# A change to a kernel

A Trainium2 kernel in raw Bass. Each change is traced through the code before it is run; then its result is given, and at the end why.

## The inputs

From the reference program:

~~~python
kernel_name = 'mk_flamingo_gated_d2_seqx_r8_6de8d7'
~~~

The reference program's inputs, by name, type and shape:

~~~text
x: float32 [16, 128, 256]
ctx_2048: float32 [16, 128, 256]
mask_Bx1x2048_fk1: float32 [16, 1, 256]
g_xattn: float32 [2]
g_ffn: float32 [2]
L0_xattn_time_decay: float32 [256]
L0_xattn_time_first: float32 [256]
L0_ffn_gate_w: float32 [704, 256]
L0_ffn_up_w: float32 [704, 256]
L0_ffn_down_w: float32 [256, 704]
L0_ffn_gate_s: float32 [704]
L0_ffn_up_s: float32 [704]
L0_ffn_down_s: float32 [256]
L1_xattn_Wq: float32 [128, 128]
L1_xattn_bq: float32 [128]
L1_xattn_Wk: float32 [128, 128]
L1_xattn_bk: float32 [128]
L1_xattn_Wv: float32 [128, 128]
L1_xattn_bv: float32 [128]
L1_ffn_Wg: float32 [256, 8]
L1_ffn_W1: float32 [8, 256, 352]
L1_ffn_W3: float32 [8, 256, 352]
L1_ffn_W2: float32 [8, 352, 256]
L1_ffn_sw1: float32 [256, 352]
L1_ffn_sw3: float32 [256, 352]
L1_ffn_sw2: float32 [352, 256]
~~~

## The kernel

This version passes the check below. Parts that the changes do not touch are left out, as marked.

~~~python
from contextlib import ExitStack
import concourse.bass as bass
from concourse import mybir
fp32 = mybir.dt.float32
bf16 = mybir.dt.bfloat16
u32 = mybir.dt.uint32
ALU = mybir.AluOpType
ACT = mybir.ActivationFunctionType
AX = mybir.AxisListType
P = 128
B, C = 16, 256
NG, GB = 4, 4
GT = GB * P
INTER = 704
NI = -(-INTER // P)
HEADS, HD = 16, 8
T = 256
NE, EH = 8, 352
NH = -(-EH // P)
CAP = B * P // NE
SLOTS = NE * CAP
NEG = 1000000.0
EPS = 1e-5
STACK = 60
def width(i, n):
    return min(P, n - i * P)
class Chain:
    def __init__(self, eng, sem, start=0):
        self.eng, self.sem, self.start, self.n = eng, sem, start, 0
    def do(self, ins):
        ins.then_inc(self.sem, 1)
        self.n += 1
        return self.n
    def wait(self, n=None):
        self.eng.wait_ge(self.sem, self.start + (self.n if n is None else n))
def flamingo_kernel(nc, x, ctx, mask, g_xattn, g_ffn, time_decay, time_first, gate_wT, up_wT, down_wT,
                    gate_s, up_s, down_s, wqT, bq, wkT, bk, wvT, bv, Wg, W1, W3, W2, sw1, sw3, sw2, out):
    stack_scr = nc.dram_tensor("stack_scr", [B, 2, STACK * HEADS, T], bf16).ap()
# ... lines 39 to 41 left out
    xt = x.rearrange("b p c -> p b c")
    ct = ctx.rearrange("b p c -> p b c")
    ot = out.rearrange("b p c -> p b c")
    with ExitStack() as keep:
# ... lines 46 to 49 left out
        psum = keep.enter_context(nc.psum_tensor("psum", [P, 8 * 512], fp32))
        bank = [psum[:, i * 512:(i + 1) * 512] for i in range(8)]
        X = sb("X", [P, B, C])
        ident = sb("ident", [P, P])
        tg = sb("tg", [P, 4])
        neghalf = sb("neghalf", [P, GB])
        stats = sb("stats", [P, GB, 6])
        mv = sb("mv", [P, GB, 2])
        veps = sb("veps", [P, GB])
# ... lines 59 to 72 left out
        gw = space_w[:, 0:2 * INTER].rearrange("p (h i) -> p h i", h=2)
        uw = space_w[:, 2 * INTER:4 * INTER].rearrange("p (h i) -> p h i", h=2)
        dw = space_w[:, 4 * INTER:].rearrange("p (i c) -> p i c", c=C)
        Z4 = space_w[:, 0:B * (C + 1)].rearrange("p (b c) -> p b c", c=C + 1)
        Z2 = space_a[:, 0, :].rearrange("p (b c) -> p b c", b=GB)
        ZT, TH, H1 = (space_a[:, i, :].rearrange("p (h t) -> p h t", h=2) for i in (1, 2, 3))
# ... lines 79 to 87 left out
        m_z4T = sem("m_z4T")
        m_zt = sem("m_zt")
        s_late = sem("s_late")
# ... lines 91 to 97 stand in the diff
            alone(ch.eng)
            for i in range(n):
                last = ch.do(ch.eng.bn_aggr(mv[:, i, :], stats[:, i, :]))
            ch.wait()
            return ch.eng.tensor_scalar(veps[:, 0:n], mv[:, 0:n, 1], EPS, None, ALU.add)
        def layer_norm_steps(ch, src, dst, n, s_var, s_rstd, nth):
            layer_norm_stats(ch, src, n).then_inc(s_var, 1)
            ch.eng.wait_ge(s_rstd, nth)
            for i in range(n):
                last = ch.eng.tensor_scalar(dst(i), src(i), mv[:, i, 0:1], rstd[:, i:i + 1],
                                            ALU.subtract, ALU.mult)
                if i < n - 1:
                    ch.do(last)
            return last
        LN_STEPS = lambda n: n + n + n - 1
        def power_step(eng, n, s_var, s_rstd, nth):
            eng.wait_ge(s_var, nth)
            eng.tensor_tensor(rstd[:, 0:n], veps[:, 0:n], neghalf[:, 0:n], ALU.pow).then_inc(s_rstd, 1)
# ... lines 116 to 131 left out
        def pool_power4(pool, g):
            pool.wait_ge(m_var, g + 1)
            pool.tensor_tensor(rstd4[:, GB * g:GB * (g + 1)], veps4[:, GB * g:GB * (g + 1)], neghalf[:, :],
                               ALU.pow).then_inc(m_rstd, 1)
# ... lines 136 to 142 left out
        def dve_turn4(dve, g, h, to):
            dve.wait_ge(m_z4T, 2 * g + h + 1)
            dve.tensor_copy(ZT4[:, h, GT * g:GT * (g + 1)], to).then_inc(m_zt, 1)
        with ExitStack() as part:
# ... lines 147 to 149 left out
            def sbw(name, shape, dt=fp32):
                return sb(name, shape, dt, wkv)
            def semp(name):
                return sem(name, part)
            at_one = []
            def primed(name):
                at_one.append(semp(name))
                return at_one[-1]
            hgs = sbp("hgs", [P, NI])
            hgu = sbp("hgu", [P, NI])
            HP = sbp("HP", [P, 8, GT])
            CV = sbw("CV", [P, GB, C])
            dsb = sbw("dsb", [P, C])
            gs = sbw("gs", [P, NI])
            us = sbw("us", [P, NI])
            gates = sbw("gates", [P, 4])
            td = sbw("td", [P, 2])
            tf = sbw("tf", [P, 2])
            tdx = sbw("tdx", [P, 2])
            decay = sbw("decay", [P, 2])
            upos = sbw("upos", [P, 2])
            uneg = sbw("uneg", [P, 2])
            steps01 = sbw("steps01", [P, GB, P])
            DEC = sbw("DEC", [P, 2, GT])
            mrow = sbw("mrow", [B, T])
            mtmp = sbw("mtmp", [B, 3, T])
# ... lines 176 to 181 stand in the diff
            PB = sbw("PB", [P, 2, GB, P])
            SA = sbw("SA", [P, 2, GT])
            SB = sbw("SB", [P, 2, GT])
            NUM = sbw("NUM", [P, 2, GT])
            DEN = sbw("DEN", [P, 2, GT])
            Y = sbw("Y", [P, 2, GT])
            s_ld = semp("s_ld")
            s_wts = semp("s_wts")
            s_x = semp("s_x")
# ... lines 191 to 194 left out
            s_dv0 = semp("s_dv0")
# ... lines 196 to 198 left out
            s_mp = semp("s_mp")
            s_zero = semp("s_zero")
            s_mst = semp("s_mst")
# ... lines 202 to 207 stand in the diff
            s_exp = semp("s_exp")
            s_pab = semp("s_pab")
            s_scan = semp("s_scan")
# ... lines 211 to 219 left out
            s_gu = semp("s_gu")
            s_th = semp("s_th")
            s_h = primed("s_h")
            s_dn = primed("s_dn")
            s_x2 = primed("s_x2")
            WB = [bank[4], bank[5]]
            DB = [bank[6], bank[7]]
            after_wkv = []
            def pe_wkv_in(pe, g, h):
                n = 2 * g + h
                if h == 0:
                    pe.wait_ge(s_z1, g + 1)
                    pe.wait_ge(s_x1, 2 * g)
                pe.wait_ge(s_exp, 2 * n)
                for b in range(GB):
                    last = pe.transpose(WB[0][:, b * P:(b + 1) * P], Z1[:, b, h * P:(h + 1) * P], ident[:])
                last.then_inc(s_kT, 1)
                if h == 0:
                    pe.wait_ge(s_c, 16 * (g + 1))
                pe.wait_ge(s_pab, 2 * n)
                for b in range(GB):
                    last = pe.transpose(WB[1][:, b * P:(b + 1) * P], CV[:, b, h * P:(h + 1) * P], ident[:])
                last.then_inc(s_vT, 1)
            def act_exps(act, g, h):
                act.wait_ge(s_kT, 2 * g + h + 1)
                act.wait_ge(s_y, 2 * g)
                kT = WB[0][:, :].rearrange("p (b t) -> p b t", b=GB)
                act.activation(EB[:, h, :, 1:P], kT[:, :, 1:P], ACT.Exp, bias=uneg[:, h:h + 1]).then_inc(s_exp, 1)
                act.activation(EA[:, h, :, 1:P], kT[:, :, 0:P - 1], ACT.Exp, bias=upos[:, h:h + 1]).then_inc(s_exp, 1)
            def dve_products(dve, g, h):
                n = 2 * g + h
                vT = WB[1][:, :].rearrange("p (b t) -> p b t", b=GB)
                dve.wait_ge(s_vT, 1 + n + 1)
                dve.wait_ge(s_exp, 2 * n + 2)
                dve.wait_ge(s_y, 2 * g)
                dve.tensor_tensor(PA[:, h, :, 1:P], EA[:, h, :, 1:P], vT[:, :, 0:P - 1], ALU.mult).then_inc(s_pab, 1)
                dve.tensor_tensor(PB[:, h, :, :], EB[:, h, :, :], vT, ALU.mult).then_inc(s_pab, 1)
            def dve_scans(dve, g, h):
                n = 2 * g + h
                flat = lambda t: t[:, h, :, :].rearrange("p b t -> p (b t)")
                dve.tensor_tensor_scan(out=SB[:, h, :], data0=DEC[:, h, :], data1=flat(EA), initial=0.0,
                                       op0=ALU.mult, op1=ALU.add).then_inc(s_scan, 1)
                dve.wait_ge(s_pab, 2 * n + 1)
                dve.tensor_tensor_scan(out=SA[:, h, :], data0=DEC[:, h, :], data1=flat(PA), initial=0.0,
                                       op0=ALU.mult, op1=ALU.add).then_inc(s_scan, 1)
            def pool_sums(pool, g, h):
                n = 2 * g + h
                flat = lambda t: t[:, h, :, :].rearrange("p b t -> p (b t)")
                pool.wait_ge(s_scan, 2 * n + 1)
                pool.tensor_tensor(DEN[:, h, :], SB[:, h, :], flat(EB), ALU.add).then_inc(s_den, 1)
                pool.wait_ge(s_scan, 2 * n + 2)
                pool.tensor_tensor(NUM[:, h, :], SA[:, h, :], flat(PB), ALU.add).then_inc(s_num, 1)
            def dve_recip(dve, g, h):
                dve.wait_ge(s_den, 2 * g + h + 1)
                dve.reciprocal(DEN[:, h, :], DEN[:, h, :]).then_inc(s_rec, 1)
            def pool_quot(pool, g, h):
                n = 2 * g + h
                pool.wait_ge(s_rec, n + 1)
                pool.wait_ge(s_num, n + 1)
                pool.wait_ge(s_yT, 2 * g)
                pool.tensor_tensor(Y[:, h, :], NUM[:, h, :], DEN[:, h, :], ALU.mult).then_inc(s_y, 1)
            def pe_wkv_out(pe, g):
                pe.wait_ge(s_y, 2 * g + 2)
                for k in range(2):
                    for b in range(2):
                        for h in range(2):
                            i = 2 * k + b
                            last = pe.transpose(WB[k][:, b * C + h * P:b * C + (h + 1) * P],
                                                Y[:, h, i * P:(i + 1) * P], ident[:])
                    last.then_inc(s_yT, 1)
            def dve_x1(dve, g):
                for k in range(2):
                    dve.wait_ge(s_yT, 2 * g + k + 1)
# ... lines 293 to 310 stand in the diff
                pe.wait_ge(s_h, 1 + NI * g)
                for h in range(2):
                    for b in range(GB):
                        last = pe.transpose(bank[h][:, b * P:(b + 1) * P], Z2[:, b, h * P:(h + 1) * P], ident[:])
                    last.then_inc(s_z2T, 1)
            def act_zt(act, g):
# ... lines 317 to 373 stand in the diff
                    for primed_sem in at_one:
                        sp.sem_inc(primed_sem, 1)
                    def load_x(g):
                        sp.dma_start(X[:, bass.ds(GB * g, GB), :], xt[:, bass.ds(GB * g, GB), :]).then_inc(s_x, 16)
                    def load_ctx(g):
                        sp.dma_start(CV[:, :, :], ct[:, bass.ds(GB * g, GB), :]).then_inc(s_c, 16)
                    small = [(gates[:, 0:2], g_xattn.partition_broadcast(P)), (gates[:, 2:4], g_ffn.partition_broadcast(P)),
# ... lines 381 to 390 stand in the diff
                    with nc.allow_non_contiguous_dma(reason="small vectors"):
                        load_x(0)
                        sp.dma_start(mrow[:], mask).then_inc(s_mask, 16)
                        load_ctx(0)
                        for dst, src in small:
                            sp.dma_start(dst, src).then_inc(s_ld, 16)
                    sp.dma_start(gw[:, :, :], gate_wT.rearrange("(h p) i -> p h i", p=P)).then_inc(s_wts, 16)
# ... lines 398 to 404 stand in the diff
                                     (wsh1[:, :, :], sw1.rearrange("(h p) e -> p h e", p=P)),
                                     (wsh3[:, :, :], sw3.rearrange("(h p) e -> p h e", p=P)),
# ... lines 407 to 415 stand in the diff
                        return stack_scr[:, side, (48 + lo) * HEADS:(48 + hi) * HEADS, :]
                    def same(row, n):
                        return row.unsqueeze(1).broadcast_to([B, n * HEADS, T])
# ... lines 419 to 421 left out
                    rows = [(mask_rows(0, 0, 3), same(mparts[:, 0, 0, :], 3)), (mask_rows(0, 3, 5), same(mparts[:, 0, 1, :], 2)),
# ... lines 423 to 429 left out
                    for dst, src in rows:
                        sp.dma_start(dst, src).then_inc(s_mst, 16)
# ... lines 432 to 435 left out
                    for a in range(N_ZERO):
                        sp.dma_start(cz[a], zeros[:, 0:2 * C]).then_inc(s_zero, 16)
                    sp.wait_ge(s_mst, 16 * N_ROWS)
                    sp.wait_ge(s_zero, 2 * 16 * N_ZERO)
                @block.scalar
                def _(act):
                    act.wait_ge(s_ld, 16 * N_SMALL)
                    act.activation(tg[:], gates[:], ACT.Tanh).then_inc(s_act0, 1)
                    act.activation(tdx[:], td[:], ACT.Exp).then_inc(s_act0, 1)
                    act.wait_ge(s_act0, 2)
                    act.activation(decay[:], tdx[:], ACT.Exp, scale=-1.0).then_inc(s_act0, 1)
                    act.wait_ge(s_dv0, 2)
# ... lines 448 to 460 stand in the diff
                    pool.memset(neghalf[:], -0.5).then_inc(s_pool0, 1)
                    pool.memset(ident[:], 0.0).then_inc(s_pool0, 1)
# ... lines 463 to 468 left out
                    pool.memset(onesb[:], 1.0).then_inc(s_pool0, 1)
                    pool.memset(wgt[:, :, :], 0.0).then_inc(s_pool0, 1)
# ... lines 471 to 489 stand in the diff
                    pe.wait_ge(s_mask, 16)
                    for h in range(2):
                        last = pe.transpose(bank[7][:, h * B:(h + 1) * B], mrow[:, h * P:(h + 1) * P], ident[0:B, 0:B])
                    last.then_inc(s_mT, 1)
# ... lines 494 to 516 stand in the diff
                    def mask_part(r):
                        ch.wait()
# ... lines 519 to 524 left out
                        ch.do(dve.tensor_tensor(mtmp[:, :, :], mtmp[:, :, :], mparts[:, :, r, :], ALU.subtract))
                    mask_part(0)
# ... lines 527 to 538 stand in the diff
                        ch.do(dve.tensor_scalar(DEC[:, h, :], steps01[:, :, :].rearrange("p b t -> p (b t)"),
                                                decay[:, h:h + 1], None, ALU.mult))
                    ch.wait()
                    for h in range(2):
                        dve_products(dve, 0, h)
                        dve_scans(dve, 0, h)
# ... lines 545 to 578 stand in the diff
                def sbp(name, shape, dt=fp32):
                    return sb(name, shape, dt, att)
                def semp(name):
                    return sem(name, att)
                NS = GB
                HALF = HEADS // 2
                QKA = sbp("QKA", [P, NS, 2, HALF, T], bf16)
                VP = sbp("VP", [P, NS, 2, HEADS, 32])
# ... lines 587 to 590 left out
                PARTS = sbp("PARTS", [P, 6, T], bf16)
                VF = sbp("VF", [P, 2, P])
# ... lines 593 to 597 left out
                YA = sbp("YA", [P, 2, P])
# ... lines 599 to 653 left out
                def rows_of(h):
                    lo = 64 * (h // HALF)
# ... lines 656 to 658 left out
                def score(pe, k, n, tt, SBK):
                    rows, h = rows_of(head_of(n))
                    return pe.matmul(SBK[n % 2][:, tt * T:(tt + 1) * T], QKA[rows, k, 0, h, tt * P:(tt + 1) * P],
                                     QKA[rows, k, 1, h, :], start=True, stop=True)
                def score_T(pe, k, i, st, j):
                    rows, h = rows_of(4 * j + i)
# ... lines 665 to 733 left out
                def dve_stats(dve, ch, b, step):
# ... lines 735 to 740 left out
                    else:
                        ch.wait()
                        dve.tensor_scalar(veps[:, 0:1], mv[:, 0:1, 1], EPS, None, ALU.add).then_inc(a_var, 1)
                LN_COUNT = lambda b: 1 if isinstance(b, int) and b < GB else b - 2
                def dve_z3(dve, b):
# ... lines 746 to 749 left out
                    dve.tensor_scalar(Z3[:], xb(b), mv[:, n, 0:1], rstd[:, n:n + 1], ALU.subtract, ALU.mult).then_inc(a_z3, 1)
                def dve_vf(dve, b):
# ... lines 752 to 754 left out
                    dve.tensor_tensor(VF[:, :, :], MISC[:, 0:T].rearrange("p (s c) -> p s c", s=2),
                                      bvb[:, :].unsqueeze(1).broadcast_to([P, 2, P]), ALU.add).then_inc(a_vf, 1)
                def dve_reduce(dve, g, k, n, SBK=SBK):
# ... lines 758 to 761 left out
                    dve.tensor_reduce(MX[:, par, head_of(n), :], SBK[n % 2][:, :].rearrange("p (a s) -> p a s", a=2),
                                      axis=AX.X, op=ALU.max).then_inc(a_red, 1)
# ... lines 764 to 776 left out
                def dve_y(dve, ch, b):
                    ch.wait()
                    for tt in range(2):
                        dst = YA[:, tt, :].rearrange("p (j i d) -> p j i d", j=4, i=4)
                        src = yt[:, tt, 0, :].rearrange("p (j r) -> p j r", j=4)[:, :, 0:27]\
# ... lines 782 to 784 left out
                    dst = YA[:, :, :].rearrange("p t (j i d) -> p t j i d", j=4, i=4)[:, :, :, 3, :]
                    src = yt[:, :, 1, :].rearrange("p t (j r) -> p t j r", j=4)[:, :, :, 0:8]
                    dve.tensor_tensor(dst, src, RD[:, :, :, 3].unsqueeze(3).broadcast_to([P, 2, 4, 8]), ALU.mult)\
                        .then_inc(a_ya, 1)
                def dve_x3(dve, b):
                    dve.wait_ge(a_yo, b + 1)
                    dve.tensor_tensor(xb(b), xb(b), MISC[:, 0:T], ALU.add).then_inc(a_x3, 1)
# ... lines 792 to 794 left out
                def act_qk(act, b):
# ... lines 796 to 798 left out
                    for c in range(2):
                        act.activation(QK[:, c * T:(c + 1) * T], MISC[:, c * T:(c + 1) * T], ACT.Identity,
                                       bias=bqk[:, c:c + 1]).then_inc(a_qk, 1)
# ... lines 802 to 809 left out
                def act_nm(act, b):
# ... lines 811 to 813 left out
                    act.activation(NM[:], MISC[0:2 * HEADS, 0:P], ACT.Copy, scale=-1.0).then_inc(a_nm, 1)
# ... lines 815 to 824 left out
                def pool_masked(pool, g, k):
                    pool.wait_ge(a_qk, 2 * (GB * g + k) + 2)
                    pool.wait_ge(a_cx[k], 32 * (g + 1))
                    pool.tensor_tensor(QK2, QK2, MB[:, k, :].unsqueeze(1).broadcast_to([P, 2, T]), ALU.mult).then_inc(a_masked, 1)
                def pool_rest(pool, b, r):
                    pool.wait_ge(a_part, 2 * b + r + 1)
                    pool.tensor_tensor(QK2 if r == 0 else part_of(2), QK2, part_of(r), ALU.subtract).then_inc(a_rest, 1)
                def pool_vp(pool, g, k):
# ... lines 833 to 836 left out
                    for st in range(2):
                        for i in range(4):
                            lo = 9 * i if i < 3 else 0
                            dst = VP[:, k, st, :, :].rearrange("p (j i) c -> p j i c", i=4)[:, :, i, lo:lo + 8]
                            src = VF[:, st, :].rearrange("p (j i d) -> p j i d", j=4, i=4)[:, :, i, :]
# ... lines 842 to 860 left out
                def sp_ctx(sp, g, k):
                    sp.dma_start(CX[:, k, :], ctx[bass.ds(GB * g + k, 1), :, :].rearrange("b p c -> (b p) c")).then_inc(a_cx[k], 16)
                    sp.dma_start(MB[:, k, :], mask[bass.ds(GB * g + k, 1), :].broadcast_to([P, T])).then_inc(a_cx[k], 16)
                def sp_store(sp, g, k):
# ... lines 865 to 867 left out
                    to = stack_scr[bass.ds(b, 1), :, 0:6 * P, :].rearrange("o q (r c) t -> (o c) q r t", c=P)
                    for side, block, parts in ((0, 0, (0, 3)), (1, 0, (3, 6)), (0, 3, (0, 2)), (1, 3, (4, 6)),
                                               (0, 5, (0, 1)), (1, 5, (5, 6))):
                        lo, hi = parts
                        dst, src = to[:, side, block:block + hi - lo, :], PARTS[:, lo:hi, :]
                        sp.dma_start(dst, src).then_inc(a_scr, 16)
# ... lines 874 to 889 left out
                def sp_max_fill(sp, g, k):
                    sp.wait_ge(a_mscr, 16 * (GB * g + k + 1))
                    alone(sp)
                    for half in range(2):
                        lo = 64 * half + STACK - 3
# ... lines 895 to 901 left out
                def turns(eng, slot, ch, sem_, per_batch):
# ... lines 903 to 906 left out
                    group = lambda g: Chain(eng, sem_, after + per_batch * GB * (g - 1)) if ch else None
# ... lines 908 to 919 left out
                DB = [bank[2], bank[3]]
                G3 = NG - 1
                LN4, TURN4 = 3, 9
                with nc.Block() as block:
                    @block.sync
                    def _(sp):
# ... lines 926 to 953 left out
                        with sp.Fori(0, NG - 2) as g:
                            for k in range(3, 3 + GB):
                                sp_batch(*at(g, 0, k))
                        for b in range(GB * (NG - 2) + 3, B):
# ... lines 958 to 964 stand in the diff
                            act_tanh(act, G3, i)
                            if i == 0:
                                act_part(act, 0, 1)
                            elif i > 1:
# ... lines 969 to 975 left out
                        act.wait_ge(s_dn, 1 + 2 * NG)
# ... lines 977 to 1026 left out
                    def _(pe):
# ... lines 1028 to 1036 left out
                        def pair():
# ... lines 1038 to 1040 left out
                                pe.wait_ge(a_vf, AHEAD_V)
                                pe_mxT(pe, 0, 0)
                            if (b, p) == (1, 3):
# ... lines 1044 to 1050 stand in the diff
                                project(0)
                            if i == 5:
                                pair()
                            pe_gu(pe, G3, i, (1,))
                            if i == 5:
                                pair()
                            if i % 2 == 1:
# ... lines 1058 to 1065 stand in the diff
                        pe.wait_ge(a_red, 2 * HEADS)
                        def slot(_, g, k, p):
                            b = GB * g + k
# ... lines 1069 to 1073 left out
                            elif there(b):
# ... lines 1075 to 1112 left out
                    def _(dve):
# ... lines 1114 to 1124 left out
                        for i in range(NI):
                            if i == NI - 1:
                                reduces(0, 0, 4)
                            dve_h1(dve, fch, G3, i)
                            dve_h(dve, fch, G3, i)
                            if i % 2 == 1:
                                dve_vf(dve, i // 2)
# ... lines 1132 to 1140 stand in the diff
                            b = GB * g + k
                            if p == 0 and there(b, AHEAD_Q):
                                dve_stats(dve, ch, b + AHEAD_Q, 0)
# ... lines 1144 to 1170 left out
        with ExitStack() as part:
            def sbp(name, shape, dt=fp32):
                return sb(name, shape, dt, part)
            def semp(name):
                return sem(name, part)
            at_one = []
            def primed(name):
                at_one.append(semp(name))
# ... lines 1179 to 1203 left out
            TH = sbp("THs", [P, NH, GT])
            H1 = sbp("H1s", [P, NH, GT])
# ... lines 1206 to 1243 left out
            m_gath = [semp(f"m_gath{g}") for g in range(NG)]
# ... lines 1245 to 1247 left out
            with nc.Block() as block:
                @block.sync
                def _(sp):
# ... lines 1251 to 1290 left out
                    for g in range(NG):
                        sp.wait_ge(m_out, GB * g + GB)
                        sp.dma_start(ot[:, GB * g:GB * (g + 1), :], X[:, GB * g:GB * (g + 1), :]).then_inc(m_stored, 16)
                    sp.wait_ge(m_stored, 16 * NG)
                @block.gpsimd
                def _(pool):
# ... lines 1297 to 1302 left out
                    pool.iota(tok[:], pattern=[[P, B]], base=SLOTS, channel_multiplier=1).then_inc(m_pool, 1)
# ... lines 1304 to 1324 left out
                def _(act):
                    def tanh_shared(g, i, first=False):
# ... lines 1327 to 1330 left out
                        act.activation(TH[0:m, i, :], bank[2 * i][0:m, :], ACT.Tanh, scale=0.5).then_inc(m_th, 1)
# ... lines 1332 to 1374 left out
                def _(pe):
# ... lines 1376 to 1465 left out
                    def step(e2, s, last=False):
                        e = 2 * e2 + s
                        ahead = (e2 + (s + 1) // 2, (s + 1) % 2)
# ... lines 1469 to 1480 left out
                def _(dve):
# ... lines 1482 to 1556 left out
                    before = ch.n
# ... lines 1558 to 1588 left out
def kernel(**inputs):
# ... lines 1590 to 1610 left out
    for name, v in laid.items():
        arrays[f"in_{name}"] = _np.ascontiguousarray(v)
        args.append(nc.dram_tensor(f"in_{name}", v.shape, _mybir.dt.from_np(v.dtype), kind="ExternalInput").ap())
    args.append(nc.dram_tensor("out_x", (B, P, C), fp32, kind="ExternalOutput").ap())
# ... lines 1615 to 1617 left out
~~~

## The check

Each version is built for the chip and then run in the instruction-level simulator with its race detector on. The run must end, and the outputs must be finite and agree with the reference within bounds. A version can fail by a data race, a semaphore race, a deadlock, NaN or inf, wrong values, a read of memory that it has not written, or a refusal by the build. The simulator fills memory that was never written with NaN and refuses most reads of bytes that still belong to an earlier tile.

## Change 1, to the kernel above

~~~diff
--- before.py
+++ after.py
@@ -91,7 +91,7 @@
         s_alone = {e: sem(f"s_alone_{e}") for e in ("sp", "dve", "pe", "pool")}
         def alone(eng):
             eng.sem_inc(s_alone[{nc.sync: "sp", nc.vector: "dve", nc.tensor: "pe", nc.gpsimd: "pool"}[eng]], 1)
-        def layer_norm_stats(ch, src, n):
+        def layer_norm_stats(ch, src, n, stats=stats, mv=mv, veps=veps):
             for i in range(n):
                 last = ch.do(ch.eng.bn_stats(stats[:, i, :], src(i)))
             ch.wait(last)
@@ -176,6 +176,12 @@
             mparts = sbw("mparts", [B, 3, 3, T], bf16)
             onesb = sbw("onesb", [B, T], bf16)
             Z1 = sbw("Z1", [P, GB, C])
+            stats1 = sbw("stats1", [P, GB, 6])
+            mv1 = sbw("mv1", [P, GB, 2])
+            veps1 = sbw("veps1", [P, GB])
+            negm1 = sbw("negm1", [P, GB])
+            rstd1 = sbw("rstd1", [P, GB])
+            shift1 = sbw("shift1", [P, GB])
             EA = sbw("EA", [P, 2, GB, P])
             EB = sbw("EB", [P, 2, GB, P])
             PA = sbw("PA", [P, 2, GB, P])
@@ -202,6 +208,10 @@
             s_dvech = semp("s_dvech")
             s_var1 = semp("s_var1")
             s_rstd1 = semp("s_rstd1")
+            s_shift1 = semp("s_shift1")
+            s_gate = semp("s_gate")
+            s_var2 = semp("s_var2")
+            s_rstd2 = semp("s_rstd2")
             s_z1 = semp("s_z1")
             s_kT = semp("s_kT")
             s_vT = primed("s_vT")
@@ -293,18 +303,38 @@
                     xs = X[:, bass.ds(GB * g + 2 * k, 2), :].rearrange("p b c -> p (b c)")
                     dve.scalar_tensor_tensor(out=xs, in0=WB[k][:, :], scalar=tg[:, 0:1], in1=xs,
                                              op0=ALU.mult, op1=ALU.add).then_inc(s_x1, 1)
-            CH1 = 2 * LN_STEPS(GB) + NI
+            CH1 = 2 * GB + LN_STEPS(GB) + NI
+            CH1_LAST = LN_STEPS(GB) + NI
             xt_tile = lambda g: (lambda i: X[:, bass.ds(GB * g + i, 1), :].rearrange("p b c -> p (b c)"))
-            def dve_ln1(dve, ch, g):
+            def dve_stats1(dve, ch, g):
                 dve.wait_ge(s_x, 16 * (g + 1))
-                dve.wait_ge(s_kT, 2 * g)
-                layer_norm_steps(ch, xt_tile(g), lambda i: Z1[:, i, :], GB, s_var1, s_rstd1, 2 * g + 1)\
-                    .then_inc(s_z1, 1)
+                last = layer_norm_stats(ch, xt_tile(g), GB, stats1, mv1, veps1)
+                last.then_inc(s_var1, 1)
+                dve.tensor_scalar(negm1[:, :], mv1[:, :, 0], -1.0, None, ALU.mult).then_inc(s_var1, 1)
+            def dve_z1(dve, g):
+                dve.wait_ge(s_rstd1, g + 1)
+                for i in range(GB):
+                    last = dve.tensor_scalar(Z1[:, i, :], xt_tile(g)(i), mv1[:, i, 0:1], rstd1[:, i:i + 1],
+                                             ALU.subtract, ALU.mult)
+                last.then_inc(s_z1, 1)
+            def pool_rstd1(pool, g):
+                pool.wait_ge(s_var1, 2 * g + 2)
+                pool.tensor_tensor(rstd1[:, :], veps1[:, :], neghalf[:, 0:GB], ALU.pow).then_inc(s_rstd1, 1)
+            def pool_shift1(pool, g):
+                pool.wait_ge(s_rstd1, g + 1)
+                pool.tensor_tensor(shift1[:, :], negm1[:, :], rstd1[:, :], ALU.mult).then_inc(s_shift1, 1)
+            def act_z1(act, g):
+                act.wait_ge(s_shift1, g)
+                act.wait_ge(s_kT, 2 * g)
+                for i in range(GB):
+                    last = act.activation(Z1[:, i, :], xt_tile(g)(i), ACT.Identity, bias=shift1[:, i:i + 1],
+                                          scale=rstd1[:, i:i + 1])
+                last.then_inc(s_z1, 1)
             def dve_ln2(dve, ch, g):
                 dve.wait_ge(s_x1, 2 * g + 2)
                 dve.wait_ge(s_z2T, 2 * g)
                 alone(dve)
-                layer_norm_steps(ch, xt_tile(g), lambda i: Z2[:, i, :], GB, s_var1, s_rstd1, 2 * g + 2)\
+                layer_norm_steps(ch, xt_tile(g), lambda i: Z2[:, i, :], GB, s_var2, s_rstd2, g + 1)\
                     .then_inc(s_z2, 1)
             def pe_z2T(pe, g):
                 pe.wait_ge(s_z2, g + 1)
@@ -317,57 +347,69 @@
                 for h in range(2):
                     act.wait_ge(s_z2T, 2 * g + h + 1)
                     act.activation(ZT[:, h, :], bank[h][:, :], ACT.Copy).then_inc(s_zt, 1)
+            HALF_I = INTER - (NI - 1) * P
+            HALF_T = GT // 2
             def pe_gu(pe, g, i, sides=(0, 1)):
-                m = width(i, INTER)
                 for side in sides:
                     if i == 0 and side == 0:
                         pe.wait_ge(s_zt, 2 * g + 2)
                     if i >= 2 and side == 0:
                         pe.wait_ge(s_h, 1 + NI * g + i - 1)
+                    to, w = bank[2 * (i % 2) + side], (gw, uw)[side]
                     for h in range(2):
-                        last = pe.matmul(bank[2 * (i % 2) + side][0:m, :], (gw, uw)[side][:, h, i * P:i * P + m],
-                                         ZT[:, h, :], start=(h == 0), stop=(h == 1))
-                    if side == 1:
-                        last.then_inc(s_gu, 1)
+                        if i < NI - 1:
+                            last = pe.matmul(to[:, :], w[:, h, i * P:(i + 1) * P], ZT[:, h, :], start=(h == 0), stop=(h == 1))
+                            continue
+                        for f in range(2):
+                            last = pe.matmul(to[HALF_I * f:HALF_I * (f + 1), 0:HALF_T], w[:, h, i * P:INTER],
+                                             ZT[:, h, HALF_T * f:HALF_T * (f + 1)], start=(h == 0), stop=(h == 1))
+                    last.then_inc((s_gate, s_gu)[side], 1)
+            def columns(i):
+                return slice(0, HALF_T if i == NI - 1 else GT)
             def act_tanh(act, g, i):
-                m = width(i, INTER)
-                act.wait_ge(s_gu, NI * g + i + 1)
-                act.activation(TH[0:m, i % 2, :], bank[2 * (i % 2)][0:m, :], ACT.Tanh,
-                               scale=hgs[0:m, i:i + 1]).then_inc(s_th, 1)
+                n = columns(i)
+                act.wait_ge(s_gate, NI * g + i + 1)
+                act.activation(TH[:, i % 2, n], bank[2 * (i % 2)][:, n], ACT.Tanh, scale=hgs[:, i:i + 1]).then_inc(s_th, 1)
             def dve_h1(dve, ch, g, i):
-                m = width(i, INTER)
+                n = columns(i)
                 dve.wait_ge(s_th, NI * g + i + 1)
-                ch.do(dve.scalar_tensor_tensor(out=H1[0:m, i % 2, :], in0=TH[0:m, i % 2, :], scalar=1.0,
-                                               in1=bank[2 * (i % 2)][0:m, :], op0=ALU.add, op1=ALU.mult))
+                ch.do(dve.scalar_tensor_tensor(out=H1[:, i % 2, n], in0=TH[:, i % 2, n], scalar=1.0,
+                                               in1=bank[2 * (i % 2)][:, n], op0=ALU.add, op1=ALU.mult))
             def dve_h(dve, ch, g, i):
-                m = width(i, INTER)
+                n = columns(i)
                 if i == 0:
                     dve.wait_ge(s_dn, 1 + 2 * g)
+                dve.wait_ge(s_gu, NI * g + i + 1)
                 ch.wait()
-                dve.scalar_tensor_tensor(out=HP[0:m, i, :], in0=H1[0:m, i % 2, :], scalar=hgu[0:m, i:i + 1],
-                                         in1=bank[2 * (i % 2) + 1][0:m, :], op0=ALU.mult,
+                dve.scalar_tensor_tensor(out=HP[:, i, n], in0=H1[:, i % 2, n], scalar=hgu[:, i:i + 1],
+                                         in1=bank[2 * (i % 2) + 1][:, n], op0=ALU.mult,
                                          op1=ALU.mult).then_inc(s_h, 1)
-            def pe_down(pe, g, t, DB, between=None):
+            def pe_down(pe, g, j, DB, between=None):
                 ahead = 0 if between else 1
-                if t == 0:
+                if j == 0:
                     pe.wait_ge(s_x2, 1 + 2 * g)
-                for i in range(NI):
-                    if t == 0 and i in (0, NI - 1):
-                        pe.wait_ge(s_h, 1 + NI * g + (NI - ahead if i == 0 else NI))
-                    m = width(i, INTER)
-                    last = pe.matmul(DB[t // 2][:, (t % 2) * C:(t % 2 + 1) * C], HP[0:m, i, t * P:(t + 1) * P],
-                                     dw[0:m, i, :], start=(i == 0), stop=(i == NI - 1))
-                    if between and i % 2 == 0:
-                        between()
-                if t % 2 == 1:
-                    last.then_inc(s_dn, 1)
+                    pe.wait_ge(s_h, 1 + NI * g + NI - ahead)
+                to = [DB[f][:, j * C:(j + 1) * C] for f in range(2)]
+                for f in range(2):
+                    t = 2 * f + j
+                    for i in range(NI - 1):
+                        pe.matmul(to[f], HP[:, i, t * P:(t + 1) * P], dw[:, i, :], start=(i == 0), stop=False)
+                        if between and i % 2 == 0:
+                            between()
+                if j == 0:
+                    pe.wait_ge(s_h, 1 + NI * g + NI)
+                for f in range(2):
+                    rows = slice(HALF_I * f, HALF_I * (f + 1))
+                    last = pe.matmul(to[f], HP[rows, NI - 1, j * P:(j + 1) * P], dw[rows, NI - 1, :], start=False, stop=True)
+                    if j == 1:
+                        last.then_inc(s_dn, 1)
             def dve_x2(dve, g, DB, ks=(0, 1)):
                 for k in ks:
                     dve.wait_ge(s_dn, 1 + 2 * g + k + 1)
                     xs = X[:, bass.ds(GB * g + 2 * k, 2), :].rearrange("p b c -> p (b c)")
                     dve.scalar_tensor_tensor(out=xs, in0=DB[k][:, :], scalar=tg[:, 2:3], in1=xs,
                                              op0=ALU.mult, op1=ALU.add).then_inc(s_x2, 1)
-            N_SMALL, N_ROWS, N_ZERO = 13, 14, SLOTS // P // 2
+            N_SMALL, N_ROWS, N_ZERO = 15, 14, SLOTS // P // 2
             with nc.Block() as block:
                 @block.sync
                 def _(sp):
@@ -381,10 +423,8 @@
                              (td[:], time_decay), (tf[:], time_first),
                              (gs[:, 0:NI - 1], gate_s[0:(NI - 1) * P].rearrange("(i p) -> p i", p=P)),
                              (us[:, 0:NI - 1], up_s[0:(NI - 1) * P].rearrange("(i p) -> p i", p=P)),
-                             (gs[0:width(NI - 1, INTER), NI - 1:NI],
-                              gate_s[(NI - 1) * P:INTER].rearrange("(p a) -> p a", a=1)),
-                             (us[0:width(NI - 1, INTER), NI - 1:NI],
-                              up_s[(NI - 1) * P:INTER].rearrange("(p a) -> p a", a=1)),
+                             *[(dst[HALF_I * f:HALF_I * (f + 1), NI - 1:NI], src[(NI - 1) * P:INTER].rearrange("(p a) -> p a", a=1))
+                               for dst, src in ((gs, gate_s), (us, up_s)) for f in range(2)],
                              (dsb[:], down_s.partition_broadcast(P)), (bvb[:], bv.partition_broadcast(P)),
                              (bqk[:, 0:1], bq), (bqk[:, 1:2], bk), (wq[:], wqT)]
                     assert len(small) == N_SMALL
@@ -398,7 +438,12 @@
                     sp.dma_start(uw[:, :, :], up_wT.rearrange("(h p) i -> p h i", p=P)).then_inc(s_wts, 16)
                     n5 = (NI - 1) * P
                     sp.dma_start(dw[:, 0:NI - 1, :], down_wT[0:n5, :].rearrange("(i p) c -> p i c", p=P)).then_inc(s_wts, 16)
-                    sp.dma_start(dw[0:INTER - n5, NI - 1, :], down_wT[n5:INTER, :]).then_inc(s_wts, 16)
+                    for f in range(2):
+                        sp.dma_start(dw[HALF_I * f:HALF_I * (f + 1), NI - 1, :], down_wT[n5:INTER, :]).then_inc(s_wts, 16)
+                    sp.wait_ge(s_vT, 1 + 2)
+                    load_ctx(1)
+                    for g in range(1, NG):
+                        load_x(g)
                     sp.wait_ge(s_pool0, 10)
                     for dst, src in ((wk[:], wkT), (wv[:], wvT),
                                      (wgt[:, :, 0:NE], Wg.rearrange("(h p) e -> p h e", p=P)),
@@ -407,9 +452,8 @@
                                      (wsh2[:, 0:2, :], sw2[0:2 * P, :].rearrange("(i p) c -> p i c", p=P)),
                                      (wsh2[0:EH - 2 * P, 2, :], sw2[2 * P:EH, :])):
                         sp.dma_start(dst, src).then_inc(s_late, 16)
-                    with sp.Fori(1, NG) as g:
+                    with sp.Fori(2, NG) as g:
                         sp.wait_ge(s_vT, 1 + 2 * g)
-                        load_x(g)
                         load_ctx(g)
                     sp.wait_ge(s_mp, 1)
                     def mask_rows(side, lo, hi):
@@ -448,13 +492,23 @@
                     act.wait_ge(s_pool0, 5)
                     act_exps(act, 0, 0)
                     act_exps(act, 0, 1)
-                    act.wait_ge(s_dv0, 4)
-                    with act.Fori(0, NG - 1) as g:
-                        act_zt(act, g)
+                    act.wait_ge(s_dv0, 3)
+                    act_z1(act, 1)
+                    act_exps(act, 1, 0)
+                    act_zt(act, 0)
+                    def act_group(g, last):
                         for i in range(NI):
                             act_tanh(act, g, i)
-                            if i < 2:
-                                act_exps(act, g + 1, i)
+                            if i == 0:
+                                act_exps(act, g + 1, 1)
+                            if i == 3 and not last:
+                                act_z1(act, g + 2)
+                        if not last:
+                            act_exps(act, g + 2, 0)
+                        act_zt(act, g + 1)
+                    with act.Fori(0, NG - 2) as g:
+                        act_group(g, False)
+                    act_group(NG - 2, True)
                     act.wait_ge(s_late, 16 * 7)
                 @block.gpsimd
                 def _(pool):
@@ -471,19 +525,28 @@
                     pool.wait_ge(s_pool0, 10)
                     pool.affine_select(out=ident[:], in_=ident[:], compare_op=ALU.not_equal, fill=1.0, base=0,
                                        pattern=[[-1, P]], channel_multiplier=1).then_inc(s_id, 1)
-                    power_step(pool, GB, s_var1, s_rstd1, 1)
+                    pool_rstd1(pool, 0)
                     for h in range(2):
                         pool_sums(pool, 0, h)
                     for h in range(2):
                         pool_quot(pool, 0, h)
-                    power_step(pool, GB, s_var1, s_rstd1, 2)
-                    with pool.Fori(0, NG - 1) as g:
-                        power_step(pool, GB, s_var1, s_rstd1, 2 * g + 3)
-                        for h in range(2):
-                            pool_sums(pool, g + 1, h)
-                        for h in range(2):
-                            pool_quot(pool, g + 1, h)
-                        power_step(pool, GB, s_var1, s_rstd1, 2 * g + 4)
+                    pool_rstd1(pool, 1)
+                    pool_shift1(pool, 1)
+                    power_step(pool, GB, s_var2, s_rstd2, 1)
+                    pool_sums(pool, 1, 0)
+                    def pool_group(g, last):
+                        pool_quot(pool, g + 1, 0)
+                        pool_sums(pool, g + 1, 1)
+                        if not last:
+                            pool_rstd1(pool, g + 2)
+                            pool_shift1(pool, g + 2)
+                        pool_quot(pool, g + 1, 1)
+                        power_step(pool, GB, s_var2, s_rstd2, g + 2)
+                        if not last:
+                            pool_sums(pool, g + 2, 0)
+                    with pool.Fori(0, NG - 2) as g:
+                        pool_group(g, False)
+                    pool_group(NG - 2, True)
                 @block.tensor
                 def _(pe):
                     pe.wait_ge(s_id, 1)
@@ -494,23 +557,31 @@
                     for h in range(2):
                         pe_wkv_in(pe, 0, h)
                     pe_wkv_out(pe, 0)
-                    pe.wait_ge(s_wts, 64)
-                    with pe.Fori(0, NG - 1) as g:
-                        pe_z2T(pe, g)
+                    pe.wait_ge(s_wts, 80)
+                    pe_wkv_in(pe, 1, 0)
+                    pe_z2T(pe, 0)
+                    def pe_group(g, last):
                         for i in range(NI):
                             pe_gu(pe, g, i)
-                            if i < 2:
-                                pe_wkv_in(pe, g + 1, i)
-                        pe.wait_ge(s_dv0, 6)
+                            if i == 0:
+                                pe_wkv_in(pe, g + 1, 1)
+                            if i == NI - 2:
+                                pe_wkv_out(pe, g + 1)
+                        pe.wait_ge(s_dv0, 4)
                         pe.wait_ge(s_mT2, 1)
-                        for t in range(GB):
-                            if t == 2:
-                                pe_wkv_out(pe, g + 1)
-                            pe_down(pe, g, t, DB)
+                        pe_down(pe, g, 0, DB)
+                        if not last:
+                            pe_wkv_in(pe, g + 2, 0)
+                        pe_z2T(pe, g + 1)
+                        pe_down(pe, g, 1, DB)
+                    with pe.Fori(0, NG - 2) as g:
+                        pe_group(g, False)
+                    pe_group(NG - 2, True)
                 @block.vector
                 def _(dve):
                     ch = Chain(dve, s_dvech)
-                    dve_ln1(dve, ch, 0)
+                    dve_stats1(dve, ch, 0)
+                    dve_z1(dve, 0)
                     dve.wait_ge(s_mask, 16)
                     for j, (mul, add) in enumerate(((-NEG, 0.0), (NEG, -NEG), (-1.0, 1.0))):
                         ch.do(dve.tensor_scalar(mtmp[:, j, :], mrow[:], mul, add, ALU.mult, ALU.add))
@@ -527,12 +598,9 @@
                     dve.wait_ge(s_ld, 16 * N_SMALL)
                     dve.tensor_scalar(upos[:], tf[:], 0.0, -1.0, ALU.max, ALU.mult).then_inc(s_dv0, 1)
                     dve.tensor_scalar(uneg[:], tf[:], 0.0, None, ALU.min).then_inc(s_dv0, 1)
-                    m = width(NI - 1, INTER)
-                    for lo, hi, q in ((0, NI - 1, P), (NI - 1, NI, m)):
-                        dve.tensor_scalar(hgs[0:q, lo:hi], gs[0:q, lo:hi], 0.5, None, ALU.mult).then_inc(s_dv0, 1)
-                    dve.wait_ge(s_dv0, 4)
-                    for lo, hi, q in ((0, NI - 1, P), (NI - 1, NI, m)):
-                        ch.do(dve.tensor_tensor(hgu[0:q, lo:hi], hgs[0:q, lo:hi], us[0:q, lo:hi], ALU.mult))
+                    dve.tensor_scalar(hgs[:], gs[:], 0.5, None, ALU.mult).then_inc(s_dv0, 1)
+                    dve.wait_ge(s_dv0, 3)
+                    ch.do(dve.tensor_tensor(hgu[:], hgs[:], us[:], ALU.mult))
                     dve.wait_ge(s_act0, 3)
                     dve.wait_ge(s_pool0, 10)
                     for h in range(2):
@@ -545,34 +613,45 @@
                     for h in range(2):
                         dve_recip(dve, 0, h)
                     mask_part(1)
+                    dve_stats1(dve, ch, 1)
                     dve_x1(dve, 0)
                     dve_ln2(dve, ch, 0)
                     mask_part(2)
+                    dve_products(dve, 1, 0)
+                    dve_scans(dve, 1, 0)
                     dve.wait_ge(s_mT, 1)
                     dve.tensor_copy(maskT[:, :, :].rearrange("p h b -> p (h b)"), bank[7][:, 0:2 * B]).then_inc(s_mT2, 1)
-                    dve.wait_ge(s_wts, 64)
-                    dve.tensor_tensor(dw[:, 0:NI - 1, :], dw[:, 0:NI - 1, :],
-                                      dsb[:, :].unsqueeze(1).broadcast_to([P, NI - 1, C]), ALU.mult).then_inc(s_dv0, 1)
-                    dve.tensor_tensor(dw[0:m, NI - 1, :], dw[0:m, NI - 1, :], dsb[0:m, :], ALU.mult).then_inc(s_dv0, 1)
+                    dve.wait_ge(s_wts, 80)
+                    dve.tensor_tensor(dw[:, :, :], dw[:, :, :], dsb[:, :].unsqueeze(1).broadcast_to([P, NI, C]),
+                                      ALU.mult).then_inc(s_dv0, 1)
                     ch.do(dve.tensor_scalar(wq[:], wq[:], HD ** -0.5, None, ALU.mult))
                     ch.do(dve.tensor_scalar(bqk[:, 0:1], bqk[:, 0:1], HD ** -0.5, None, ALU.mult))
                     before = ch.n
-                    with dve.Fori(0, NG - 1) as g:
-                        ch = Chain(dve, s_dvech, before + CH1 * g)
-                        dve_ln1(dve, ch, g + 1)
+                    def dve_group(ch, g, last):
+                        dve_recip(dve, g + 1, 0)
                         for i in range(NI):
                             dve_h1(dve, ch, g, i)
                             dve_h(dve, ch, g, i)
-                            if i < 2:
-                                dve_products(dve, g + 1, i)
-                                dve_scans(dve, g + 1, i)
-                            elif i in (2, NI - 1):
-                                dve_recip(dve, g + 1, i // 3)
-                        dve_x1(dve, g + 1)
+                            if i == 0:
+                                dve_products(dve, g + 1, 1)
+                                dve_scans(dve, g + 1, 1)
+                            if i == 1 and not last:
+                                dve_stats1(dve, ch, g + 2)
+                            if i == 2:
+                                dve_recip(dve, g + 1, 1)
+                            if i == 4:
+                                dve_x1(dve, g + 1)
                         dve_ln2(dve, ch, g + 1)
+                        if not last:
+                            dve_products(dve, g + 2, 0)
+                            dve_scans(dve, g + 2, 0)
                         dve_x2(dve, g, DB)
-                        assert ch.n == CH1
-                    after_wkv.append(before + CH1 * (NG - 1))
+                        assert ch.n == (CH1_LAST if last else CH1)
+                    with dve.Fori(0, NG - 2) as g:
+                        dve_group(Chain(dve, s_dvech, before + CH1 * g), g, False)
+                    before += CH1 * (NG - 2)
+                    dve_group(Chain(dve, s_dvech, before), NG - 2, True)
+                    after_wkv.append(before + CH1_LAST)
                     dve.wait_ge(s_x2, 1 + 2 * (NG - 1))
             wkv.close()
             with ExitStack() as att:
@@ -958,7 +1037,6 @@
                             sp_batch(*divmod(b, GB))
                     @block.scalar
                     def _(act):
-                        act_zt(act, G3)
                         act_qk(act, 0)
                         act_part(act, 0, 0)
                         for i in range(NI):
@@ -1044,7 +1122,6 @@
                                 pe.wait_ge(a_nm, 1)
                                 pe_proj_k(pe, 0, AHEAD_V)
                                 pe_proj_q(pe, 0, AHEAD_V)
-                        pe_z2T(pe, G3)
                         for i in range(NI):
                             pe_gu(pe, G3, i, (0,))
                             if i == 0:
@@ -1058,8 +1135,8 @@
                                 values(i // 2)
                             elif i > 0:
                                 project(i // 2)
-                        for t in range(GB):
-                            pe_down(pe, G3, t, DB, pair)
+                        for j in range(2):
+                            pe_down(pe, G3, j, DB, pair)
                         while pairs:
                             pair()
                         pe.wait_ge(s_x2, 1 + 2 * NG)
@@ -1132,9 +1209,8 @@
                             elif i > 0:
                                 dve_z3(dve, i // 2 + 1)
                         reduces(0, 4, 16)
-                        dve_x2(dve, G3, DB, (0,))
                         reduces(1, 0, 12)
-                        dve_x2(dve, G3, DB, (1,))
+                        dve_x2(dve, G3, DB)
                         reduces(1, 12, 16)
                         dve.wait_ge(a_mg, 1)
                         def slot(ch, g, k, p):
~~~

### Trace

1. The hunks in order.
- `layer_norm_stats` takes stats/mv/veps as parameters.
- New SBUF tiles: stats1, mv1, veps1, negm1, rstd1, shift1.
- New semaphores: s_shift1, s_gate, s_var2, s_rstd2.
- `dve_ln1` becomes dve_stats1, dve_z1 (group 0), pool_rstd1, pool_shift1 and act_z1 (groups 1 to 3).
- `pe_gu`, act_tanh, dve_h1, dve_h: the last 64-row block is folded into 128 partitions by 256 columns. `pe_down` runs per column half j.
- SP: the 64-row tails are loaded twice, N_SMALL is 15, x loads come early, ctx(1) is hoisted.
- All engine loops are re-pipelined with the last trip peeled. The attention part drops act_zt and pe_z2T for G3 and does dve_x2 once.

2. Constants. NI = ceil(704/128) = 6 and HALF_I = 704 - 640 = 64. HALF_T = 256. The old small list had 13 entries with two tails; four tails give 15. Weight DMAs: gw, uw, dw main and two tails make 5, so 80. That matches `s_wts, 80`.

3. DVE chain count. LN_STEPS(4) = 11. Per group: dve_h1 does 6, dve_stats1 does 4 bn_stats and 4 bn_aggr = 8 = 2*GB, dve_ln2 does 11. Total 25 = CH1; the last has 17 = CH1_LAST. Is ch.wait() sound where unchained instructions intervene? It only waits for counted ones. In dve_stats1, veps1 and negm1 increment s_var1 by 2 per group, and `s_var1, 2 * g + 2` waits for both. negm1 reads mv1 after ch.wait() in the helper. Sound.

4. Is `alone(ch.eng)` inside the helper legal in every place? It is a sem_inc on the DVE's own semaphore, unchanged. `ch.wait(last)` with last an int also stays.

5. dve_z1(0): s_rstd1 >= 1, mv1 complete through the s_var1 wait of Pool. Does DVE itself observe mv1? `ch.wait()` did. s_z1 becomes 1. For g=1, act_z1 waits `s_shift1, g` = 1. pool_shift1 is called for g = 1, 2, 3, so after call g s_shift1 = g. rstd1 was read by shift1, which completes after pool_rstd1(g). Fine.

6. Overwrite hazards on stats1 tiles. dve_stats1(1) rewrites mv1, veps1, negm1. A reader of mv1 for group 0: dve_z1(0), on DVE, without a chain wait; same engine. Is DVE ordered against itself for write-after-read? Between them mask_part's waits and the waits on s_vT, s_exp, which depend on s_z1, settle it. Group 2: dve_stats1(g+2) at i=1 in trip g=0 rewrites veps1, negm1. Readers are pool_rstd1(1), pool_shift1(1). What does DVE hold? It did dve_products(1,0), waiting on s_vT and s_exp >= 5..6; exp(1,0) follows s_kT >= 3, which follows s_z1 >= 2, which follows s_shift1 >= 1. Ordered transitively. X reads by ACT do not conflict with statistics.

7. rstd1/shift1 rewritten by pool_rstd1(2): the reader act_z1(1) finished? Pool did pool_sums(1,0), waiting s_scan >= 3, whose scan follows products needing s_exp 6, after s_kT 3, after s_z1 >= 2. Ordered. For group 3: pool_group(1) is preceded by pool_sums(2,0), same argument.

8. X hazards. act_z1(g) reads X group g; dve_x1(g) writes it later, after s_yT(g), which follows Z1(g). Does act_z1 observe s_x? Via shift1 from statistics that waited s_x. Transitive. s_x waits `16 * (g + 1)` while load_x(1..3) are issued with no wait between them. Several DMAs in flight share s_x: the wait s_x >= 32 can be met by increments of load_x(2) or load_x(3) before load_x(1) has landed. Previously load_x(g) followed `s_vT, 1 + 2 * g`, which implied the earlier x was consumed. Is anything between the three now? The lines are
`load_ctx(1)`
`for g in range(1, NG): load_x(g)`
with nothing between. DVE dve_stats1(1) waits `s_x, 16 * 2`. The loads are split over 16 engines, each posting +1. The skill's page on DMA says "wait sem >= 16·(k+1)" can pass before DMA k has landed because DMA k+1's engine completions fill the count. Here k=1: load_x(2)'s engine parts may fill in.

9. Does another wait close it? DVE before dve_stats1(1): products(0), scans(0), recip(0), mask_part(1); none depends on x(1). Then stats read X[:, 4..7]. So s_x value 32 is not a proof that load_x(1) is complete. The existing code issues other batches on one semaphore (s_ld, s_wts, s_late, s_mst), but each waits for the full total, which is a different case. The s_x wait at an intermediate value 32 of a possible 64 is new. Is one queue FIFO? The Trainium skill's DMA page says completion is not FIFO per issuing engine. So different increments can meet this wait: a semaphore race, which a race detector can report from ordering alone.

10. Correction check: is SP held elsewhere so that loads 2 and 3 come after the reader's wait? SP waits s_vT >= 3, that is both (0,h) vT transposes, then issues all four. DVE's stats1(1) comes later than that. No hold.

11. load_ctx: s_c waits `16 * (g + 1)`; ctx(1) after s_vT >= 3, ctx(g) after s_vT >= 1+2g, and those need ctx(g-1). One in flight. CV overwrite is after its last read. Fine.

12. PSUM and order on PE. pe_wkv_in(g+1,0): `s_z1, g+2` and `s_x1, 2(g+1)`: at g+1=1 it needs s_x1 >= 2, dve_x1(0), done before DVE waits on products(1,0). WB[1] is thus free. Trip g: pe_wkv_in(g+2,0) needs s_x1 2(g+2), given by dve_x1(g+1) at i=4, after PE's wkv_out at i = 4. DVE x1 at i=4 waits s_yT; PE issues gu(4), then wkv_out, needing s_y 2g+4; Pool quot(g+1,1) needs recip at i=2. No cycle. pe_z2T(g+1) waits s_z2 g+2 and s_h 1+NI(g+1); DVE gives both before products(g+2,0). ACT: act_z1(g+2) at i=3 needs shift1, given by Pool after stats at i=1. s_kT 2(g+2) is given by PE at i=0. Closed.

13. Folded tail: output at partitions 64 to 127, weights on 64 columns, K=128; start partition 64 is legal. Two f groups share bank 0/1 with disjoint quadrants, so start flags do not interfere. pe_down tail: operands both at rows 64*f, K=64, row start 64 matches. f=0 and f=1 use row tiles 0 and 64 into different banks DB[0], DB[1], yet with f=0's full-array matmuls earlier. The start of j=1 clears bits over the bank, but j=0 is closed by then. Token mapping t = 2f + j: tail HP columns j*P of half f correspond to token block 2f+j. Correct; DB[f] holds blocks 2f, 2f+1, as dve_x2 expects.
s_dn: both increments come at j=1, f=0 then f=1. Fine.

14. Partial gs: the tails fill 128 rows, so full-tile hgs reads are written. s_dv0 totals 3 then 4, matching act's 3 and pe's 4.

15. Weighing. Folding, counts and cycles close. The open fault is that load_x(1), load_x(2) and load_x(3) share s_x in flight while dve_stats1(1) waits for 32. The data read of X group 1 would be unordered as a consequence, but the wait itself is what is ambiguous. The detector is forecast to meet the semaphore race on s_x first.

Verdict before the run: it fails with a semaphore race (chance of passing: 13 in 100).

### Result

The version failed with a semaphore race.

~~~text
SemaphoreRace: DVE (I-782) waits for semaphore $113 s_x >= 32, which can be met by SP (I-81) (incremented it to 32) and also by SP (I-83) (incremented it to 64): on hardware the wait may pass after either.
~~~

## Trying a fix

Steps 8 to 10 found it. DVE (I-782) is the `s_x >= 32` wait of `dve_stats1(dve, ch, 1)`; SP (I-81) and SP (I-83) are `load_x(1)` and `load_x(3)`. Because nothing separates the three loads, only the full 64 proves that group 1 landed.

~~~diff
--- before.py
+++ after.py
@@ -308,5 +308,4 @@
             xt_tile = lambda g: (lambda i: X[:, bass.ds(GB * g + i, 1), :].rearrange("p b c -> p (b c)"))
             def dve_stats1(dve, ch, g):
-                dve.wait_ge(s_x, 16 * (g + 1))
                 last = layer_norm_stats(ch, xt_tile(g), GB, stats1, mv1, veps1)
                 last.then_inc(s_var1, 1)
@@ -581,4 +580,5 @@
                 def _(dve):
                     ch = Chain(dve, s_dvech)
+                    dve.wait_ge(s_x, 16)
                     dve_stats1(dve, ch, 0)
                     dve_z1(dve, 0)
@@ -614,4 +614,5 @@
                         dve_recip(dve, 0, h)
                     mask_part(1)
+                    dve.wait_ge(s_x, 16 * NG)
                     dve_stats1(dve, ch, 1)
                     dve_x1(dve, 0)
~~~

Only `load_x(0)` can meet 16, since the other loads follow `s_vT` 3. The second wait takes all four loads, 64, and covers groups 2 and 3 too. SP issues these loads without needing group 1's statistics, so no cycle arises. The early loads stay and the chain counts are unchanged. The main risk is a second fault in the re-pipelined loops or the folded tail that this race hid. Chance of passing: 84 in 100.

The patched version passed the check.

The run confirms that waiting for 64 removes the race the check reported; the patched version was not run on a chip. This cures the fault, since 64 needs every part of all four loads. It gives up the overlap of group 1's statistics with the loads of groups 2 and 3. A semaphore for each group at `load_x` would keep it, but no run tested that.

## Why change 1 failed

The rule comes from the Trainium skill's DMA page: the engines of a DMA finish independently, and two DMAs in flight on one semaphore can satisfy a wait meant for the first. Before the change, the wait `s_vT, 1 + 2 * g` in SP's loop meant that group g-1 had been awaited and used before `load_x(g)` went out, so only one load of `X` was in flight.

On a chip `bn_stats` could read group 1 of `X` before all of it had landed. The page reports such stale reads on trn2; for this kernel it is not run.

The trace in hindsight. The forecast before the first run was right, and steps 8 to 10 decided it.

Step 7 is false: "pool_sums(1,0), waiting s_scan >= 3". With n = 2 the waits are 5 and then 6; its conclusion holds.

Step 13 is false: "Two f groups share bank 0/1". For i = 5, `2 * (i % 2) + side` gives banks 2 and 3, one per side; the disjoint quadrants still hold.

Step 6 says "s_exp >= 5..6"; `2 * n + 2` is 6.

Step 1 says that all engine loops have the last trip peeled. SP's loop does not: it becomes `sp.Fori(2, NG)`, with its first trip hoisted. Nothing in the verdict rests on this.

The patched version keeps the folding, the chain counts and the new pipeline order, and the check found no second fault in them in the simulator.

To carry over. When DMA loads are hoisted out of a loop whose wait spaced them, check every wait on their shared semaphore. A value below the total of all loads that may be in flight by the time the wait passes does not prove that any one of them has landed. A load whose increments come after the wait, or after the increments that the wait counted, does not matter: the wait for 16 in the patch is sound although the total is 64. Otherwise wait for the full total, give each load its own semaphore, or keep the later loads behind the wait.
